# A change to a kernel

A Trainium2 kernel in raw Bass. Each change is traced through the code before it is run; then its result is given, and at the end why.

## The inputs

The reference program's inputs, by name, type and shape:

~~~text
L0_attn_hidden_states: float32 [16, 512, 128]
L0_attn_Wq: float32 [128, 128]
L0_attn_bq: float32 [128]
L0_attn_Wk: float32 [128, 128]
L0_attn_bk: float32 [128]
L0_attn_Wv: float32 [128, 128]
L0_attn_bv: float32 [128]
L0_attn_Wo: float32 [128, 128]
L0_attn_bo: float32 [128]
L0_attn_rel_bias: float32 [32, 16]
L0_ffn_W1: float32 [8, 128, 512]
L0_ffn_b1: float32 [8, 512]
L0_ffn_W2: float32 [8, 512, 128]
L0_ffn_b2: float32 [8, 128]
L0_ffn_Wg: float32 [128, 8]
L0_ffn_bg: float32 [8]
~~~

## The kernel

This version passes the check below. Parts that the changes do not touch are left out, as marked.

~~~python
from contextlib import ExitStack
import numpy as np
import concourse.bass as bass
from concourse import mybir
from concourse.alu_op_type import AluOpType as ALU
F32 = mybir.dt.float32
BF16 = mybir.dt.bfloat16
F16 = mybir.dt.float16
I32 = mybir.dt.int32
U32 = mybir.dt.uint32
ACT = mybir.ActivationFunctionType
AXX = mybir.AxisListType.X
P = 128
S = 512
D = 128
H = 16
HD = D // H
T = S // P
BUCKETS = 32
FAR = 59
HALF = 64
NPARTS = 3
STACK = NPARTS * NPARTS * HD
STEPS = (S // HALF - 1) * NPARTS
ROWS1 = STACK + STEPS
ROWS2 = ROWS1 + NPARTS
UH = 8
BW = 2 * HALF - 6
B1W = P + HALF
FWD = 192
BIAS_SCALE = 16.0
LOW_SCALE = 2048.0
LEAD = 12
EPS = 1e-5
RSQRT_SEED = 1597463007.0
NEWTON = 3
LN_STEPS = 4 + 3 * NEWTON
E = 8
TOPK = 2
DFF = 512
FT = DFF // P
TILE = 2 * P
TJ = TILE // P
ROW = D + 4
ID_COL, W_COL = D, D + 1
C_IDS = 0
C_IOTA8 = C_IDS + T
C_SIGN = C_IOTA8 + E
C_BASE = C_SIGN + E
C_PADID = C_BASE + E
C_IOTA = C_PADID + TJ
DEEP = 4
class Seq:
    def __init__(self, i, p):
        self.i, self.p, self.b = i, p, 2 * i + p
    def next(self, k):
        return Seq(self.i + (self.p + k) // 2, (self.p + k) % 2)
    @property
    def known(self):
        return isinstance(self.b, int)
def layer(nc, ctx, nb, io, out):
    sb = lambda name, shape, dt: ctx.enter_context(nc.sbuf_tensor(name, shape, dt))
    pb = lambda name, shape, dt: ctx.enter_context(nc.psum_tensor(name, shape, dt))
    sem = lambda name: ctx.enter_context(nc.semaphore(name))
    dram = lambda name, shape, dt: nc.dram_tensor(name, shape, dt, kind="Internal").ap()
    tokens = nb * S
    region = tokens + TILE
    ntiles = TOPK * tokens // TILE + E - 1
    ntiles += -ntiles % DEEP
    numbers_w = C_IOTA + ntiles
# ... lines 71 to 96 left out
    rest = sb("rest", [P, S], F32)
    qparts = sb("qparts", [P, NPARTS, S], BF16)
    kparts = sb("kparts", [P, NPARTS, S], BF16)
    ctxu = [sb(f"ctxu{n}", [P, S], F32) for n in range(2)]
    ctxt = sb("ctxt", [P, S], F32)
# ... lines 102 to 108 left out
    mrest = sb("mrest", [UH * T, P], F32)
    mparts = [sb(f"mparts{n}", [UH * T, NPARTS, P], BF16) for n in range(2)]
    dparts = sb("dparts", [STEPS, NPARTS, H], BF16)
    drest = sb("drest", [STEPS, H], F32)
    dsel = sb("dsel", [STEPS, H], F32)
    wg = sb("wg", [P, E], F32)
    bg = sb("bg", [P, E], F32)
    numbers = sb("numbers", [P, numbers_w], F32)
    order = sb("order", [P, 2, P], BF16)
    rows = sb("rows", [P, T, TOPK, ROW], F32)
    padrows = sb("padrows", [P, TJ, ROW], F32)
    rowst = sb("rowst", [P, S], F32)
    logits = sb("logits", [P, T, E], F32)
    top = sb("top", [P, T, E], F32)
    topi = sb("topi", [P, T, E], U32)
    choice = sb("choice", [P, T, TOPK], F32)
    chosen = sb("chosen", [P, T * TOPK, E], F32)
    picked = sb("picked", [P, T * TOPK, E], F32)
    chosenb = sb("chosenb", [P, T, E], BF16)
    gate_d = sb("gate_d", [P, T], F32)
    gate_e = sb("gate_e", [P, T], F32)
    gate_s = sb("gate_s", [P, T], F32)
    token_base = sb("token_base", [P, 1], F32)
    counts = sb("counts", [P, E], F32)
    place = sb("place", [P, T, E], F32)
    slot_f = sb("slot_f", [P, T * TOPK], F32)
    slot_i = sb("slot_i", [P, T * TOPK], U32)
    b1col = sb("b1col", [P, E * DFF // P], F32)
    b2col = sb("b2col", [P, E * D // P], F32)
    bcols = sb("bcols", [P, NPARTS, (E * DFF + E * D) // P], BF16)
    brest = sb("brest", [P, E * DFF // P], F32)
    ones3 = sb("ones3", [NPARTS, TILE], BF16)
    w1 = stacks[:, 0].rearrange("p k h s -> p (k h s)").bitcast(F32)
    w2 = stacks[:, 1].rearrange("p k h s -> p (k h s)").bitcast(F32)
    tab_row = q32[:, 0:ntiles].bitcast(I32)
    tab_off = q32[:, ntiles:2 * ntiles].bitcast(I32)
    tab_gelu = q32[:, 2 * ntiles:3 * ntiles]
    tab_silu = k32[:, 0:ntiles]
    tab_half = k32[:, ntiles:2 * ntiles]
    tab_pad = k32[:, 2 * ntiles:2 * ntiles + E].bitcast(I32)
    s1p = [pb(f"s1p{n}", [P, S], F32) for n in range(2)]
    s2p = [pb(f"s2p{n}", [P, 2, S], F32) for n in range(2)]
    pvp = pb("pvp", [P, S], F32)
    misc = pb("misc", [P, S], F32)
    bias_scr = dram("bias_scr", (P, H, S), F32)
    qk_scr = [dram(f"qk_scr{n}", (2, NPARTS, P, S), BF16) for n in range(2)]
    ctx_scr = [dram(f"ctx_scr{n}", (4, P, S), F32) for n in range(2)]
    m_scr = [dram(f"m_scr{n}", (NPARTS, UH * T, P), BF16) for n in range(2)]
    disp = dram("disp", (E * region + TILE, ROW), F32)
    b_scr = dram("b_scr", (NPARTS, E * DFF + E * D), BF16)
    rden_scr = [dram(f"rden_scr{n}", (P, S // HD), F32) for n in range(2)]
    flat0 = pt[0][:].rearrange("p a t s -> p (a t s)")
    bias_rows = pt[1][:].rearrange("p a t s -> p (a t) s")
    toep2 = flat0[:, 0:H * BW].rearrange("p (h w) -> p h w", h=H)
    at = H * BW
    toep1 = flat0[:, at:at + H * B1W].rearrange("p (h w) -> p h w", h=H)
    at += H * B1W
    steprows = flat0[0:STEPS, at:at + UH * S // 2].bitcast(BF16).rearrange("p (h s) -> p h s", h=UH)
    at += UH * S // 2
    stepmask = flat0[0:STEPS, at:at + S + NPARTS]
    at += S + NPARTS
    onehot = flat0[0:BUCKETS, at:at + S]
    spare = [pt[n][:].rearrange("p a t s -> p (a t s)") for n in range(2)]
    cut = lambda n, at, width: spare[n][:, at:at + width]
    per_expert = tokens // TILE
    few = cut(0, 0, E * per_expert).rearrange("p (e n) -> p e n", e=E)
    before = cut(0, 1024, ntiles * E).rearrange("p (n e) -> p n e", e=E)
    weighed = cut(0, 2048, ntiles * E).rearrange("p (n e) -> p n e", e=E)
    tcount = cut(0, 3072, E)
    tsum = cut(0, 3088, E)
    cnt = cut(0, 3104, E)
    one8 = cut(0, 3120, E)
    tab_e = cut(0, 3136, ntiles)
    tab_t = cut(0, 3264, ntiles)
    tab_r = cut(0, 3392, ntiles)
    gelu = [cut(1, 4 * TILE * n, 4 * TILE).rearrange("p (f n) -> p f n", f=FT) for n in range(2)]
    acts = [cut(1, 4 * TILE * (2 + n), 4 * TILE).rearrange("p (f n) -> p f n", f=FT) for n in range(2)]
    xg = [cut(1, 4096 + TJ * ROW * n, TJ * ROW).rearrange("p (j r) -> p j r", j=TJ) for n in range(DEEP)]
    xgt = [cut(1, 5248 + TILE * n, TILE) for n in range(2)]
    w1t = [cut(1, 5760 + DFF * n, DFF) for n in range(2)]
    yw = [cut(1, 6784 + TJ * D * n, TJ * D).rearrange("p (j d) -> p j d", j=TJ) for n in range(2)]
    ids = [cut(1, 7296 + 4 * n, TJ).bitcast(U32) for n in range(DEEP)]
    wts = [cut(1, 7312 + 4 * n, TJ) for n in range(DEEP)]
    b1t = [cut(1, 7328 + DFF // 2 * n, DFF // 2)[0:NPARTS].bitcast(BF16) for n in range(2)]
    b1rows = vp[0][0:NPARTS].rearrange("s t h c -> s (t h c)").bitcast(BF16)
    b2rows = spare[0][0:NPARTS, 4864:4864 + E * DFF // 2].bitcast(BF16)
    hp = [s2p[n][:].rearrange("p b (f n) -> p (b f) n", n=TILE) for n in range(2)]
    xgtp = [s1p[n][:, 0:TILE] for n in range(2)]
    yp = [pvp[:, 0:TJ * D].rearrange("p (j d) -> p j d", j=TJ), misc[:, 0:TJ * D].rearrange("p (j d) -> p j d", j=TJ)]
    bias_consts_in = sem("bias_consts_in")
    consts_in = sem("consts_in")
    ones_set = sem("ones_set")
    bias_ps = sem("bias_ps")
    bias_sb = sem("bias_sb")
    bias_out = sem("bias_out")
    toep_in = sem("toep_in")
    bias_chain = sem("bias_chain")
    steps_set = sem("steps_set")
    steps_out = sem("steps_out")
    static_in = sem("static_in")
    band_set = sem("band_set")
    bqs_set = sem("bqs_set")
    x_in = [sem(f"x_in{n}") for n in range(2)]
    ln_chain = sem("ln_chain")
    xn_set = sem("xn_set")
    misc_full = sem("misc_full")
    misc_free = sem("misc_free")
    parts_chain = sem("parts_chain")
    qk_parts = sem("qk_parts")
    qk_out = [sem(f"qk_out{n}") for n in range(2)]
    stack_in = [sem(f"stack_in{n}") for n in range(4)]
    s1_full = sem("s1_full")
    s1_free = sem("s1_free")
    m_parts = sem("m_parts")
    m_chain = sem("m_chain")
    m_out = [sem(f"m_out{n}") for n in range(2)]
    m_in = [sem(f"m_in{n}") for n in range(4)]
    s2_full = sem("s2_full")
    exp_done = sem("exp_done")
    pv_done = sem("pv_done")
    ctx_copied = sem("ctx_copied")
    ctx_out = [sem(f"ctx_out{n}") for n in range(2)]
    den_in = sem("den_in")
    rden_set = sem("rden_set")
    rden_out = sem("rden_out")
    norm_in = sem("norm_in")
    ctxt_set = sem("ctxt_set")
    xres_in = sem("xres_in")
    xres_set = sem("xres_set")
    x2_out = sem("x2_out")
    ln2_chain = sem("ln2_chain")
    rows_set = sem("rows_set")
    gate_chain = sem("gate_chain")
    gate_diff = sem("gate_diff")
    gate_exp = sem("gate_exp")
    chosen_set = sem("chosen_set")
    slots_set = sem("slots_set")
    dispatched = sem("dispatched")
    bcol_in = sem("bcol_in")
    bcol_chain = sem("bcol_chain")
    bcol_set = sem("bcol_set")
    bcol_out = sem("bcol_out")
    brow_in = sem("brow_in")
    dummy_set = sem("dummy_set")
    base_set = sem("base_set")
    w_in = sem("w_in")
    table_chain = sem("table_chain")
    pads_set = sem("pads_set")
    padded = sem("padded")
    tables_set = sem("tables_set")
    xg_in = [sem(f"xg_in{n}") for n in range(DEEP)]
    meta_set = sem("meta_set")
    xgt_full = sem("xgt_full")
    xgt_set = sem("xgt_set")
    h_full = sem("h_full")
    functions_set = sem("functions_set")
    silu_set = sem("silu_set")
    acts_set = sem("acts_set")
    y_full = sem("y_full")
    y_set = sem("y_set")
    y_out = sem("y_out")
    w1_in = [sem(f"w1_in{n}") for n in range(2)]
    rows_doubled = sem("rows_doubled")
    dummy_out = sem("dummy_out")
    dispatch_started = sem("dispatch_started")
    stats_seen = sem("stats_seen")
    logits_seen = sem("logits_seen")
    split_started = sem("split_started")
    add_started = sem("add_started")
    double_started = sem("double_started")
    LAST = nb - 1
    PROLOGUE = ["xt0", "q0", "k0", "v0", "xt1", "q1", "k1", "m0"]
    SLOT = ["gate", "rank", "m_mid", "v", "xt", "q", "k", "out", "m_end", "rowst"]
    TAIL = ["gate_a", "rank_a", "out", "rowst", "gate_b", "rank_b"]
    def slot_jobs(b):
        jobs = list(SLOT)
        if b == 0:
            jobs = [j for j in jobs if j not in ("out", "rowst")]
        if b < 2:
            jobs = [j for j in jobs if j not in ("gate", "rank")]
        if b + 2 > LAST:
            jobs = [j for j in jobs if j not in ("xt", "q", "k")]
        if b == LAST:
            jobs = [j for j in jobs if j not in ("v", "m_end")]
        return jobs
    def misc_count(seq, job):
        if not seq.known:
            return len(PROLOGUE) + len(slot_jobs(0)) + len(slot_jobs(1)) + len(SLOT) * (seq.b - 2) + SLOT.index(job) + 1
        before = len(PROLOGUE) + sum(len(slot_jobs(b)) for b in range(min(seq.b, nb)))
        return before + (TAIL if seq.b > LAST else slot_jobs(seq.b)).index(job) + 1
    def out_count(seq):
        return misc_count(seq.next(1), "out")
    def head_no(seq, h):
        return H * seq.b + h
    def slots(emit, eng):
        emit(Seq(0, 0))
        emit(Seq(0, 1))
        if nb > 4:
            with eng.Fori(1, nb // 2 - 1) as i:
                emit(Seq(i, 0))
                emit(Seq(i, 1))
        emit(Seq(nb // 2 - 1, 0))
        emit(Seq(nb // 2 - 1, 1))
    def ahead(seq, h):
        g = h + LEAD
        s = seq.next(g // H)
        return None if s.known and s.b > LAST else (s, g % H)
    def unit_buf(seq, h):
        return 2 * seq.p + h // UH
    def unit_no(seq, h):
        return 2 * seq.b + h // UH
    turns = ntiles // DEEP
    def tile_loop(emit, eng):
        emit(0)
        with eng.Fori(1, turns - 1) as m:
            emit(m)
        emit(turns - 1)
    def at_least(eng, sem_, value, from_):
        if not isinstance(from_, int) or from_ >= 0:
            eng.wait_ge(sem_, value)
    by_tile = lambda ap: ap.rearrange("(j p) r -> p j r", p=P)
    def experts_loads(sp):
        sp.wait_ge(pv_done, 4 * T * nb)
        sp.dma_start(b2rows.rearrange("s (e f) -> s e f", e=E)[:, :, 0:D], b_scr[:, E * DFF:].rearrange("s (e d) -> s e d", e=E)).then_inc(brow_in, 16)
        sp.wait_ge(pads_set, 2)
        for e in range(E):
            row = sp.value_load(tab_pad[0:1, e:e + 1], min_val=0, max_val=E * region)
            sp.dma_start(by_tile(disp[bass.ds(row, TILE)]), padrows[:]).then_inc(padded, 16)
        sp.wait_ge(brow_in, 32)
        sp.wait_ge(w_in, 32)
        sp.wait_ge(tables_set, 1)
        sp.wait_ge(padded, 16 * (E + 1))
        sp.wait_ge(dispatched, 16 * TOPK * T * nb)
        def load_tile(n, k):
            row = sp.value_load(tab_row[0:1, bass.ds(n, 1)], min_val=0, max_val=E * region)
            at_least(sp, xgt_full, n - DEEP + 1, n - DEEP)
            at_least(sp, meta_set, n - DEEP + 1, n - DEEP)
            sp.dma_start(xg[k], by_tile(disp[bass.ds(row, TILE)])).then_inc(xg_in[k], 16)
        def load_w1(n, k):
            off = sp.value_load(tab_off[0:1, bass.ds(n, 1)], min_val=0, max_val=(E - 1) * DFF)
            at_least(sp, h_full, n - 1, n - 2)
            sp.dma_start(w1t[k % 2], w1[:, bass.ds(off, DFF)]).then_inc(w1_in[k % 2], 16)
            sp.dma_start(b1t[k % 2], b1rows[:, bass.ds(off, DFF)]).then_inc(w1_in[k % 2], 16)
        for n in range(2):
            load_tile(n, n)
        for n in range(2):
            load_w1(n, n)
        def turn(m):
            for k in range(DEEP):
                n = DEEP * m + k
                left = ntiles - n if isinstance(n, int) else DEEP
                if left > 2:
                    load_tile(n + 2, (k + 2) % DEEP)
                    load_w1(n + 2, (k + 2) % DEEP)
        tile_loop(turn, sp)
        sp.wait_ge(y_out, 32 * ntiles)
    def experts_products(pe):
        pe.wait_ge(w_in, 32)
        pe.wait_ge(brow_in, 32)
        pe.wait_ge(bcol_set, 2)
        pe.wait_ge(tables_set, 1)
        def transpose_rows(n, k, m):
            pe.wait_ge(xg_in[k], 16 * (m + 1))
            at_least(pe, xgt_set, n - 1, n - 2)
            for j in range(TJ):
                mm = nc.tensor.transpose(xgtp[k % 2][:, P * j:P * j + P], xg[k][:, j, 0:D], ident[:])
            mm.then_inc(xgt_full, 1)
        def hidden(n, k, uses):
            pe.wait_ge(w1_in[k % 2], 32 * uses)
            pe.wait_ge(xgt_set, n + 1)
            at_least(pe, silu_set, n - 1, n - 2)
            for f in range(FT):
                nc.tensor.matmul(hp[k % 2][:, f, :], w1t[k % 2][:, P * f:P * f + P], xgt[k % 2], start=True, stop=False)
                mm = nc.tensor.matmul(hp[k % 2][:, f, :], b1t[k % 2][:, P * f:P * f + P], ones3[:], start=False, stop=True)
            mm.then_inc(h_full, 1)
        def back(n, k):
            off = pe.value_load(tab_off[0:1, bass.ds(n, 1)], min_val=0, max_val=(E - 1) * DFF)
            pe.wait_ge(acts_set, n + 1)
            at_least(pe, y_set, n - 1, n - 2)
            for j in range(TJ):
                for f in range(FT):
                    nc.tensor.matmul(yp[k % 2][:, j, :], acts[k % 2][:, f, P * j:P * j + P], w2[:, bass.ds(off + P * f, D)],
                                     start=(f == 0), stop=False)
                mm = nc.tensor.matmul(yp[k % 2][:, j, :], ones3[:, 0:P], b2rows[:, bass.ds(off, D)], start=False, stop=True)
            mm.then_inc(y_full, 1)
        for n in range(2):
            transpose_rows(n, n, 0)
        for n in range(2):
            hidden(n, n, 1)
        transpose_rows(2, 2, 0)
        def turn(m):
            for k in range(DEEP):
                n = DEEP * m + k
                left = ntiles - n if isinstance(n, int) else DEEP
                if left > 2:
                    hidden(n + 2, (k + 2) % DEEP, (DEEP // 2) * m + (k + 2) // 2 + 1)
                back(n, k)
                if left > 3:
                    transpose_rows(n + 3, (k + 3) % DEEP, m + (k + 3) // DEEP)
        tile_loop(turn, pe)
    def experts_functions(act):
        act.wait_ge(tables_set, 1)
        def copy_rows(n, k):
            act.wait_ge(xgt_full, n + 1)
            at_least(act, h_full, n - 1, n - 2)
            nc.scalar.copy(xgt[k % 2], xgtp[k % 2]).then_inc(xgt_set, 1)
        def functions(n, k):
            act.wait_ge(h_full, n + 1)
            at_least(act, acts_set, n - 1, n - 2)
            nc.scalar.activation(gelu[k % 2], hp[k % 2], ACT.Gelu, scale=tab_gelu[:, bass.ds(n, 1)])
            at_least(act, y_full, n - 1, n - 2)
            nc.scalar.activation(acts[k % 2], hp[k % 2], ACT.Tanh, scale=tab_half[:, bass.ds(n, 1)]).then_inc(functions_set, 1)
        for n in range(2):
            copy_rows(n, n)
        for n in range(2):
            functions(n, n)
        copy_rows(2, 2)
        def turn(m):
            for k in range(DEEP):
                n = DEEP * m + k
                left = ntiles - n if isinstance(n, int) else DEEP
                if left > 2:
                    functions(n + 2, (k + 2) % DEEP)
                if left > 3:
                    copy_rows(n + 3, (k + 3) % DEEP)
        tile_loop(turn, act)
    def chain_on(eng, sem_, before):
        done = [0]
        def link(ins):
            done[0] += 1
            ins.then_inc(sem_, 1)
            return eng.wait_ge(sem_, before + done[0])
        return link
    def experts_vectors(dve):
        link = chain_on(dve, table_chain, 0)
        link(nc.vector.tensor_copy(tab_pad, counts[:])).then_inc(pads_set, 1)
        link(nc.vector.tensor_tensor(cnt, counts[:], numbers[:, C_BASE:C_BASE + E], ALU.subtract))
        link(nc.vector.tensor_scalar(cnt, cnt, 1.0 / TILE, None, ALU.mult))
        wide = (P, E, per_expert)
        link(nc.vector.tensor_tensor(few, numbers[:, C_IOTA:C_IOTA + per_expert].rearrange("p (o n) -> p o n", o=1).to_broadcast(wide),
                                     cnt.rearrange("p (e o) -> p e o", o=1).to_broadcast(wide), ALU.is_lt))
        link(nc.vector.tensor_reduce(tcount, few, AXX, ALU.add))
        link(nc.vector.memset(one8, 1.0))
        link(nc.vector.tensor_tensor_scan(tsum, one8, tcount, 0.0, ALU.mult, ALU.add))
        wide = (P, ntiles, E)
        iota = numbers[:, C_IOTA:C_IOTA + ntiles]
        per_e = lambda ap: ap.rearrange("p (o e) -> p o e", o=1).to_broadcast(wide)
        link(nc.vector.tensor_tensor(before, per_e(tsum), iota.rearrange("p (n o) -> p n o", o=1).to_broadcast(wide), ALU.is_le))
        link(nc.vector.tensor_tensor(weighed, before, per_e(tcount), ALU.mult))
        link(nc.vector.tensor_reduce(tab_t, weighed[:, :, 0:E - 1], AXX, ALU.add))
        link(nc.vector.tensor_tensor(tab_t, iota, tab_t, ALU.subtract))
        link(nc.vector.tensor_scalar(tab_t, tab_t, float(TILE), None, ALU.mult))
        link(nc.vector.tensor_tensor(weighed, before, per_e(numbers[:, C_SIGN:C_SIGN + E]), ALU.mult))
        link(nc.vector.tensor_reduce(tab_e, before[:, :, 0:E - 1], AXX, ALU.add))
        link(nc.vector.tensor_scalar(tab_off, tab_e, float(DFF), None, ALU.mult))
        link(nc.vector.tensor_reduce(tab_silu, weighed[:, :, 0:E - 1], AXX, ALU.add))
        link(nc.vector.tensor_scalar(tab_gelu, tab_silu, -1.0, 1.0, ALU.mult, ALU.add))
        link(nc.vector.tensor_scalar(tab_half, tab_silu, 0.5, None, ALU.mult))
        link(nc.vector.scalar_tensor_tensor(tab_r, tab_e, float(region), tab_t, ALU.mult, ALU.add))
        link(nc.vector.tensor_scalar(tab_t, tab_r, -1.0, float(E * region), ALU.mult, ALU.add))
        link(nc.vector.tensor_tensor(tab_t, tab_t, before[:, :, E - 1], ALU.mult))
        nc.vector.tensor_tensor(tab_row, tab_r, tab_t, ALU.add).then_inc(tables_set, 1)
        def take_numbers(n, k, m):
            dve.wait_ge(xg_in[k], 16 * (m + 1))
            at_least(dve, y_out, 32 * (n - DEEP + 1), n - DEEP)
            nc.vector.tensor_copy(ids[k], xg[k][:, :, ID_COL])
            nc.vector.tensor_copy(wts[k], xg[k][:, :, W_COL]).then_inc(meta_set, 1)
        def activations(n, k):
            dve.wait_ge(functions_set, n + 1)
            nc.vector.scalar_tensor_tensor(acts[k % 2], acts[k % 2], tab_silu[:, bass.ds(n, 1)], hp[k % 2], ALU.add, ALU.mult).then_inc(silu_set, 1)
            dve.wait_ge(silu_set, n + 1)
            nc.vector.scalar_tensor_tensor(acts[k % 2], acts[k % 2], 0.5, gelu[k % 2], ALU.mult, ALU.add).then_inc(acts_set, 1)
        def weigh(n, k):
            dve.wait_ge(y_full, n + 1)
            at_least(dve, y_out, 32 * (n - 1), n - 2)
            for j in range(TJ):
                ins = nc.vector.tensor_scalar(yw[k % 2][:, j, :], yp[k % 2][:, j, :], wts[k][:, j:j + 1], None, ALU.mult)
            ins.then_inc(y_set, 1)
        dve.wait_ge(tables_set, 1)
        for n in range(2):
            take_numbers(n, n, 0)
        activations(0, 0)
        def turn(m):
            for k in range(DEEP):
                n = DEEP * m + k
                left = ntiles - n if isinstance(n, int) else DEEP
                if left > 1:
                    activations(n + 1, (k + 1) % DEEP)
                weigh(n, k)
                if left > 2:
                    take_numbers(n + 2, (k + 2) % DEEP, m + (k + 2) // DEEP)
        tile_loop(turn, dve)
    def experts_scatters(pool):
        pool.wait_ge(x2_out, 16 * nb)
        pool.wait_ge(dummy_out, 16)
        def turn(m):
            for k in range(DEEP):
                n = DEEP * m + k
                at_least(pool, y_out, 32 * n, n - 1)
                pool.wait_ge(y_set, n + 1).then_inc(add_started, 1)
                for j in range(TJ):
                    pool.indirect_dma_start(out, bass.IndirectOffsetOnAxis(ids[k][:, j:j + 1], 0), yw[k % 2][:, j, :], None, compute_op=ALU.add).then_inc(y_out, 16)
        tile_loop(turn, pool)
    block = ctx.enter_context(nc.Block())
    @block.sync
    def _(sp):
        for dst, src in ((rel[:], io["rel"]), (onehot, io["onehot"]), (stepmask, io["stepmask"])):
            sp.dma_start(dst, src).then_inc(bias_consts_in, 16)
        def load_x(seq):
            if not (seq.known and seq.b < 2):
                sp.wait_ge(xn_set, seq.b - 1)
            sp.dma_start(xin[seq.p][:], io["x"][bass.ds(seq.b, 1)].rearrange("o (t p) d -> p (o t) d", p=P)).then_inc(x_in[seq.p], 16)
        def store_parts(seq):
            sp.wait_ge(qk_parts, 2 * seq.b + 1)
            sp.dma_start(qk_scr[seq.p][0].rearrange("i p s -> p i s"), qparts[:]).then_inc(qk_out[0], 16)
            sp.wait_ge(qk_parts, 2 * seq.b + 2)
            sp.dma_start(qk_scr[seq.p][1].rearrange("i p s -> p i s"), kparts[:]).then_inc(qk_out[1], 16)
        def load_stack(seq, half):
            buf = 2 * seq.p + half
            if not (seq.known and seq.b < 2):
                sp.wait_ge(s2_full, 2 * (H * (seq.b - 2) + UH * (half + 1)))
            for k in range(2):
                sp.wait_ge(qk_out[k], 16 * (seq.b + 1))
            for i in range(NPARTS):
                for j in range(NPARTS):
                    r = HD * (NPARTS * i + j)
                    for dst, which, part in ((qst, 0, i), (kst, 1, j)):
                        src = qk_scr[seq.p][which, part].rearrange("(h d) s -> d h s", d=HD)
                        sp.dma_start(dst[buf][r:r + HD], src[:, UH * half:UH * half + UH, :]).then_inc(stack_in[buf], 16)
        def store_ctx(seq, g):
            sp.wait_ge(ctx_copied, 4 * seq.b + g + 1)
            sp.dma_start(ctx_scr[seq.p][g], ctxu[g % 2][:]).then_inc(ctx_out[g % 2], 16)
        load_x(Seq(0, 0))
        load_x(Seq(0, 1))
        sp.wait_ge(dummy_set, 1)
        sp.dma_start(by_tile(out[tokens:]), padrows[:, :, 0:D]).then_inc(dummy_out, 16)
        for dst, src in ((ident[:], io["ident"]), (wg[:], io["wg"]), (numbers[:], io["numbers"]), (order[:], io["order"]),
                         (bg[:], io["bg"].rearrange("(o e) -> o e", o=1).to_broadcast((P, E))),
                         (wq[:], io["wq"]), (wk[:], io["wk"]), (wv[:], io["wv"]),
                         (wo[:], io["wo"]), (bq[:], io["bq"].rearrange("(p o) -> p o", o=1)),
                         (bk[:], io["bk"].rearrange("(p o) -> p o", o=1)),
                         (bv[:], io["bv"].rearrange("(o d) -> o d", o=1).to_broadcast((P, D))),
                         (bo[:], io["bo"].rearrange("(o d) -> o d", o=1).to_broadcast((P, D))),
                         (pick[:], io["pick"].rearrange("k p n -> p k n"))):
            sp.dma_start(dst, src).then_inc(consts_in, 16)
        for buf in range(4):
            sp.dma_start(kst[buf][STACK:ROWS2], io["kstatic"].rearrange("r (o s) -> r o s", o=1).to_broadcast((ROWS2 - STACK, UH, S))).then_inc(static_in, 16)
# ... lines 556 to 562 left out
        for lo in (0, HALF):
            sp.dma_start(toep2[lo:lo + HALF], bass.AP(bias_scr.tensor, HALF - 1, [[H * S - 1, HALF], [S, H], [1, BW]])).then_inc(toep_in, 16)
        sp.dma_start(toep1, bass.AP(bias_scr.tensor, FWD + P - 1, [[H * S - 1, P], [S, H], [1, B1W]])).then_inc(toep_in, 16)
        sp.wait_ge(pads_set, 1)
        sp.dma_start(by_tile(disp[E * region:]), padrows[:]).then_inc(padded, 16)
# ... lines 568 to 574 left out
        sp.wait_ge(bcol_set, 2)
        nb1, nb2 = E * DFF // P, E * D // P
        sp.dma_start(b_scr[:, 0:E * DFF].rearrange("s (p f) -> p s f", p=P), bcols[:, :, 0:nb1]).then_inc(bcol_out, 16)
        sp.dma_start(b_scr[:, E * DFF:].rearrange("s (p f) -> p s f", p=P), bcols[:, :, nb1:]).then_inc(bcol_out, 16)
        def slot(seq):
            prev, nxt, inp = seq.next(-1), seq.next(1), seq.next(2)
# ... lines 581 to 585 left out
            if not first:
                if not (seq.known and seq.b == 1):
                    sp.wait_ge(misc_free, out_count(seq.next(-2)))
                sp.dma_start(xres[:], io["x"][bass.ds(prev.b, 1)].rearrange("o (t p) d -> p (o t) d", p=P)).then_inc(xres_in, 16)
                store_ctx(prev, 2)
            if not last:
# ... lines 592 to 603 left out
        def finish_ctx(seq):
            store_ctx(seq, 3)
            sp.wait_ge(ctx_out[0], 32 * (seq.b + 1))
            sp.wait_ge(ctx_out[1], 32 * (seq.b + 1))
            heads = ctx_scr[seq.p].rearrange("g (c r) s -> (g c) r s", r=32)
            sp.dma_start(den[:], heads[:, HD, :].rearrange("h (j n) -> h j n", j=HD)).then_inc(den_in, 16)
            sp.dma_start(ctxt[:], heads[:, 0:HD, :]).then_inc(norm_in, 16)
            sp.wait_ge(rden_set, seq.b + 1)
            sp.dma_start(rden_scr[seq.p], rden[:]).then_inc(rden_out, 16)
            sp.wait_ge(rden_out, 16 * (seq.b + 1))
            sp.dma_start(rdenb[:], rden_scr[seq.p].rearrange("(h o j) n -> h o (j n)", j=HD, o=1).to_broadcast((H, HD, S))).then_inc(norm_in, 16)
        def store_x2(seq):
            sp.wait_ge(misc_free, out_count(seq))
            sp.dma_start(out[0:tokens].rearrange("(b t p) d -> b p t d", p=P, t=T)[bass.ds(seq.b, 1)].rearrange("o p t d -> p (o t) d"),
                         x2[:]).then_inc(x2_out, 16)
        def load_expert_weights():
            sp.wait_ge(s2_full, 2 * H * LAST)
            sp.wait_ge(bcol_out, 32)
            sp.wait_ge(pv_done, 4 * T * LAST)
            sp.dma_start(b1rows, b_scr[:, 0:E * DFF]).then_inc(brow_in, 16)
            sp.dma_start(w1.rearrange("d (e f) -> d e f", e=E), io["w1"].rearrange("e d f -> d e f")).then_inc(w_in, 16)
            sp.dma_start(w2.rearrange("f (e d) -> f e d", d=D), io["w2"].rearrange("e (t f) d -> f (e t) d", f=P)).then_inc(w_in, 16)
# ... lines 626 to 637 left out
        def open_misc(count):
            if not (isinstance(count, int) and count == 1):
                pe.wait_ge(misc_free, count - 1)
        def job_xt(seq, count):
            open_misc(count)
            pe.wait_ge(xn_set, seq.b + 1)
            for t in range(T):
                mm = nc.tensor.transpose(misc[:, P * t:P * t + P], xn[:, t, :], ident[:])
            mm.then_inc(misc_full, 1)
        def job_project(seq, count, w, xt_count):
            open_misc(count)
            pe.wait_ge(misc_free, xt_count)
            nc.tensor.matmul(misc[:], w[:], xnt[seq.p][:], start=True, stop=True).then_inc(misc_full, 1)
        def job_v(seq, count):
            open_misc(count)
            for t in range(T):
                mm = nc.tensor.matmul(misc[:, D * t:D * t + D], xnt[seq.p][:, P * t:P * t + P], wv[:], start=True, stop=True)
            mm.then_inc(misc_full, 1)
        def job_m(seq, half, count):
            open_misc(count)
            pe.wait_ge(s1_free, 4 * (head_no(seq, UH * half) + UH))
            nc.tensor.transpose(misc[0:UH * T, 0:P], negm[half][:], ident[:]).then_inc(misc_full, 1)
        def job_out(seq, count):
            open_misc(count)
            pe.wait_ge(ctxt_set, seq.b + 1)
            for t in range(T):
                mm = nc.tensor.matmul(misc[:, D * t:D * t + D], ctxt[:, P * t:P * t + P], wo[:], start=True, stop=True)
            mm.then_inc(misc_full, 1)
        def job_rowst(seq, count):
            open_misc(count)
            pe.wait_ge(rows_set, seq.b + 1)
            for t in range(T):
                mm = nc.tensor.transpose(misc[:, P * t:P * t + P], rows[:, t, 0, 0:D], ident[:])
            mm.then_inc(misc_full, 1)
        def job_gate(seq, count):
            open_misc(count)
            for t in range(T):
                mm = nc.tensor.matmul(misc[:, E * t:E * t + E], rowst[:, P * t:P * t + P], wg[:], start=True, stop=True)
            mm.then_inc(misc_full, 1)
        def job_rank(seq, count):
            open_misc(count)
            pe.wait_ge(chosen_set, seq.b + 1)
            for t in range(T + 1):
                dst = misc[:, E * t:E * t + E]
                for u in range(t):
                    mm = nc.tensor.matmul(dst, order[:, 1, :], chosenb[:, u, :], start=(u == 0), stop=(t == T and u == T - 1))
                if t < T:
                    mm = nc.tensor.matmul(dst, order[:, 0, :], chosenb[:, t, :], start=(t == 0), stop=True)
            mm.then_inc(misc_full, 1)
# ... lines 687 to 716 left out
        def weigh_values(seq, h):
            t, par = h % 4, (h // 4) % 2
            g = 4 * seq.b + h // 4
            if t == 0:
                pe.wait_ge(exp_done, 8 * (g + 1))
                if not (seq.known and g == 0):
                    pe.wait_ge(ctx_copied, g)
            for c in range(4):
                mm = nc.tensor.matmul(pvp[32 * c:32 * c + 32, :], vp[seq.p][:, t, 4 * (h // 4) + c, :],
                                      pt[par][:, c, t, :], start=(t == 0), stop=(t == T - 1))
            mm.then_inc(pv_done, 1)
# ... lines 728 to 801 left out
    def _(act):
        def copy_xt(seq, count):
            act.wait_ge(misc_full, count)
            nc.scalar.copy(xnt[seq.p][:], misc[:]).then_inc(misc_free, 1)
        def copy_q(seq, count):
            act.wait_ge(misc_full, count)
            if not (seq.known and seq.b == 0):
                act.wait_ge(qk_parts, 2 * seq.b - 1)
            nc.scalar.activation(q32[:], misc[:], ACT.Identity, bias=bqs[:], scale=HD ** -0.5).then_inc(misc_free, 1)
        def copy_k(seq, count):
            act.wait_ge(misc_full, count)
            if not (seq.known and seq.b == 0):
                act.wait_ge(qk_parts, 2 * seq.b)
            nc.scalar.activation(k32[:], misc[:], ACT.Identity, bias=bk[:], scale=1.0).then_inc(misc_free, 1)
        def copy_rowst(seq, count):
            act.wait_ge(misc_full, count)
            nc.scalar.copy(rowst[:], misc[:]).then_inc(misc_free, 1)
        def gate_exponent(seq):
            act.wait_ge(gate_diff, seq.b + 1)
            nc.scalar.activation(gate_e[:], gate_d[:], ACT.Exp).then_inc(gate_exp, 1)
        def store_maxima(seq, half):
            act.wait_ge(m_parts, 2 * seq.b + half + 1)
            act.dma_start(m_scr[half].rearrange("s g n -> g s n"), mparts[half][:]).then_inc(m_out[half], 16)
        def load_maxima(seq, half):
            buf = 2 * seq.p + half
            act.wait_ge(m_out[half], 16 * (seq.b + 1))
            if not (seq.known and seq.b < 2):
                act.wait_ge(s2_full, 2 * (H * (seq.b - 2) + UH * (half + 1)))
            act.dma_start(qst[buf][ROWS1:ROWS2].rearrange("s h n -> s (h n)"),
                          m_scr[half].rearrange("s g n -> s (g n)")).then_inc(m_in[buf], 16)
        def copy_ctx(seq, g):
            n = 4 * seq.b + g
            act.wait_ge(pv_done, 4 * (n + 1))
            if not (seq.known and n < 2):
                act.wait_ge(ctx_out[g % 2], 16 * (2 * seq.b + g // 2))
            nc.scalar.copy(ctxu[g % 2][:], pvp[:]).then_inc(ctx_copied, 1)
# ... lines 838 to 900 left out
    def _(dve):
        def chain_of(sem_, before):
            return chain_on(dve, sem_, before)
        def measure(n, src, link):
            for t in range(T):
                ins = nc.vector.bn_stats(stats[n][:, t, :], src[:, t, :])
            link(ins).then_inc(stats_seen, 1)
            for t in range(T):
                ins = nc.vector.bn_aggr(mv[n][:, t, :], stats[n][:, t, :])
            link(ins)
        def guess(n, link):
            a, y = ln_a[n], ln_y[n]
            link(nc.vector.tensor_scalar(a[:], mv[n][:, :, 1], EPS, None, ALU.add))
            link(nc.vector.tensor_scalar(y[:].bitcast(I32), a[:].bitcast(I32), -0.5, RSQRT_SEED, ALU.mult, ALU.add))
        def newton(n, link):
            a, y, yy = ln_a[n], ln_y[n], ln_t[n]
            link(nc.vector.scalar_tensor_tensor(yy[:], y[:], -0.5, y[:], ALU.mult, ALU.mult))
            link(nc.vector.tensor_tensor(yy[:], yy[:], a[:], ALU.mult))
            link(nc.vector.scalar_tensor_tensor(y[:], yy[:], 1.5, y[:], ALU.add, ALU.mult))
        def ln1_measure(seq):
            dve.wait_ge(x_in[seq.p], 16 * (seq.i + 1))
            measure(0, xin[seq.p], chain_of(ln_chain, LN_STEPS * seq.b))
        def ln1_guess(seq):
            link = chain_of(ln_chain, LN_STEPS * seq.b + 2)
            guess(0, link)
            newton(0, link)
        def ln1_refine(seq):
            link = chain_of(ln_chain, LN_STEPS * seq.b + 7)
            for _ in range(NEWTON - 1):
                newton(0, link)
        def ln1_apply(seq):
            if not (seq.known and seq.b == 0):
                before = seq.next(-1)
                count = 1 if before.known and before.b == 0 else (
                    5 if before.known and before.b == 1 else misc_count(before.next(-2), "xt"))
                dve.wait_ge(misc_full, count)
            for t in range(T):
                ins = nc.vector.tensor_scalar(xn[:, t, :], xin[seq.p][:, t, :], mv[0][:, t, 0:1], ln_y[0][:, t:t + 1],
                                              ALU.subtract, ALU.mult)
            ins.then_inc(xn_set, 1)
        def layernorm_rows(seq):
            for stage in (ln1_measure, ln1_guess, ln1_refine, ln1_apply):
                stage(seq)
        def ln2_measure(seq, count):
            dve.wait_ge(misc_free, count)
            measure(1, x2, chain_of(ln2_chain, LN_STEPS * seq.b))
        def ln2_guess(seq):
            link = chain_of(ln2_chain, LN_STEPS * seq.b + 2)
            guess(1, link)
            newton(1, link)
        def ln2_refine(seq):
            link = chain_of(ln2_chain, LN_STEPS * seq.b + 7)
            for _ in range(NEWTON - 1):
                newton(1, link)
        def ln2_apply(seq, half):
            if half == 0 and not (seq.known and seq.b == 0):
                dve.wait_ge(dispatched, 16 * TOPK * T * seq.b)
            for t in (2 * half, 2 * half + 1):
                nc.vector.tensor_scalar(rows[:, t, 0, 0:D], x2[:, t, :], mv[1][:, t, 0:1], ln_y[1][:, t:t + 1],
                                        ALU.subtract, ALU.mult)
            if half:
                nc.vector.tensor_scalar(rows[:, :, :, ID_COL], numbers[:, C_IDS:C_IDS + T].rearrange("p (t o) -> p t o", o=1).to_broadcast((P, T, TOPK)),
                                        token_base[:], None, ALU.add).then_inc(rows_set, 1)
                dve.wait_ge(rows_set, seq.b + 1)
                nc.vector.tensor_scalar(token_base[:], token_base[:], float(S), None, ALU.add).then_inc(base_set, 1)
                dve.wait_ge(base_set, seq.b + 1)
        GATE_STEPS = 10
        def take_top(seq, count):
            link = chain_of(gate_chain, GATE_STEPS * seq.b)
            dve.wait_ge(misc_full, count)
            nc.vector.tensor_tensor(logits[:], misc[:, 0:T * E].rearrange("p (t e) -> p t e", t=T),
                                    bg[:].rearrange("p (o e) -> p o e", o=1).to_broadcast((P, T, E)), ALU.add).then_inc(misc_free, 1)
            dve.wait_ge(misc_free, count).then_inc(logits_seen, 1)
            for t in range(T):
                ins = nc.vector.max(top[:, t, :], logits[:, t, :])
            link(ins)
            nc.vector.tensor_tensor(gate_d[:], top[:, :, 1], top[:, :, 0], ALU.subtract).then_inc(gate_diff, 1)
        def choose(seq):
            link = chain_of(gate_chain, GATE_STEPS * seq.b + 1)
            for t in range(T):
                ins = nc.vector.max_index(topi[:, t, :], top[:, t, :], logits[:, t, :])
            link(ins)
            link(nc.vector.tensor_copy(choice[:], topi[:, :, 0:TOPK]))
            link(nc.vector.tensor_tensor(
                chosen[:], choice[:].rearrange("p t (c o) -> p (t c) o", o=1).to_broadcast((P, T * TOPK, E)),
                numbers[:, C_IOTA8:C_IOTA8 + E].rearrange("p (o e) -> p o e", o=1).to_broadcast((P, T * TOPK, E)),
                ALU.is_equal))
            both = chosen[:].rearrange("p (t c) e -> p t c e", c=TOPK)
            nc.vector.tensor_tensor(chosenb[:], both[:, :, 0, :], both[:, :, 1, :], ALU.add).then_inc(chosen_set, 1)
        def weigh_choices(seq):
            dve.wait_ge(gate_exp, seq.b + 1)
            n = GATE_STEPS * seq.b + 4
            def step(k, ins):
                ins.then_inc(gate_chain, 1)
                dve.wait_ge(gate_chain, n + k)
            step(1, nc.vector.tensor_scalar(gate_s[:], gate_e[:], 1.0, None, ALU.add))
            step(2, nc.vector.reciprocal(rows[:, :, 0, W_COL], gate_s[:]))
            step(3, nc.vector.tensor_tensor(rows[:, :, 1, W_COL], rows[:, :, 0, W_COL], gate_e[:], ALU.mult))
        def place_rows(seq, count):
            n = GATE_STEPS * seq.b + 7
            def step(k, ins):
                ins.then_inc(gate_chain, 1)
                dve.wait_ge(gate_chain, n + k)
            dve.wait_ge(misc_full, count)
            step(1, nc.vector.tensor_tensor(place[:], misc[:, 0:T * E].rearrange("p (t e) -> p t e", t=T),
                                            counts[:].rearrange("p (o e) -> p o e", o=1).to_broadcast((P, T, E)), ALU.add))
            nc.vector.tensor_tensor(counts[:], counts[:], misc[:, T * E:(T + 1) * E], ALU.add).then_inc(misc_free, 1)
            step(2, nc.vector.tensor_tensor(picked[:].rearrange("p (t c) e -> p t c e", c=TOPK), chosen[:].rearrange("p (t c) e -> p t c e", c=TOPK),
                                            place[:].rearrange("p t (o e) -> p t o e", o=1).to_broadcast((P, T, TOPK, E)), ALU.mult))
            step(3, nc.vector.tensor_reduce(slot_f[:], picked[:], AXX, ALU.add))
            if not (seq.known and seq.b == 0):
                dve.wait_ge(dispatched, 16 * TOPK * T * seq.b)
            nc.vector.tensor_copy(slot_i[:], slot_f[:]).then_inc(slots_set, 1)
        def add_v_bias(seq, count):
            dve.wait_ge(misc_full, count)
            if not (seq.known and seq.b < 2):
                dve.wait_ge(pv_done, 16 * (seq.b - 1))
            nc.vector.tensor_tensor(vp[seq.p][:, :, :, 0:HD], misc[:].rearrange("p (t h d) -> p t h d", t=T, h=H),
                                    bv[:].rearrange("p (o h d) -> p o h d", o=1, h=H).to_broadcast((P, T, H, HD)),
                                    ALU.add).then_inc(misc_free, 1)
        def split_m(seq, half, count):
            u = 2 * seq.b + half
# ... lines 1023 to 1033 left out
        def take_maxima(seq, h, tiles=range(T)):
            half = h // UH
            for t in tiles:
                dve.wait_ge(s1_full, 4 * head_no(seq, h) + t + 1)
                nc.vector.tensor_reduce(negm[half][:, (h % UH) * T + t:(h % UH) * T + t + 1], s1p[t % 2][:], AXX,
                                        ALU.max, negate=True).then_inc(s1_free, 1)
        def invert_sums(seq):
            dve.wait_ge(den_in, 16 * (seq.b + 1))
            if not (seq.known and seq.b == 0):
                dve.wait_ge(rden_out, 16 * seq.b)
            nc.vector.reciprocal(rden[:], den[:]).then_inc(rden_set, 1)
        def add_residual(seq, count):
            dve.wait_ge(misc_full, count)
            dve.wait_ge(xres_set, seq.b + 1)
            if not (seq.known and seq.b == 0):
                dve.wait_ge(x2_out, 16 * seq.b)
            nc.vector.tensor_tensor(x2[:].rearrange("p t d -> p (t d)"), misc[:], xres[:].rearrange("p t d -> p (t d)"),
                                    ALU.add).then_inc(misc_free, 1)
        chain = [0]
        def link(ins):
            chain[0] += 1
            ins.then_inc(bias_chain, 1)
            dve.wait_ge(bias_chain, chain[0])
# ... lines 1057 to 1066 left out
        link(nc.vector.tensor_tensor(dparts[:, 2, :], drest[:], dparts[:, 1, :], ALU.subtract))
        link(nc.vector.tensor_scalar(dsel[:], dparts[:, 0, :], stepmask[:, S:S + 1], None, ALU.mult))
        for s in (1, 2):
            link(nc.vector.scalar_tensor_tensor(dsel[:], dparts[:, s, :], stepmask[:, S + s:S + s + 1], dsel[:], ALU.mult, ALU.add))
        for half in range(2):
            if half:
                dve.wait_ge(steps_out, 32)
            for hh in range(UH):
                h = UH * half + hh
                ins = nc.vector.tensor_scalar(steprows[:, hh, :], stepmask[:, 0:S], dsel[:, h:h + 1], None, ALU.mult)
            ins.then_inc(steps_set, 1)
        dve.wait_ge(consts_in, 14 * 16)
        nc.vector.tensor_copy(counts[:], numbers[:, C_BASE:C_BASE + E])
        dve.wait_ge(dummy_out, 16)
        nc.vector.tensor_copy(padrows[:, :, ID_COL], numbers[:, C_PADID:C_PADID + TJ]).then_inc(pads_set, 1)
        add_v_bias(Seq(0, 0), PROLOGUE.index("v0") + 1)
        layernorm_rows(Seq(0, 1))
        dve.wait_ge(toep_in, 48)
        link(nc.vector.tensor_scalar(band2[:], toep2, 1.0 / BIAS_SCALE, None, ALU.mult))
        link(nc.vector.scalar_tensor_tensor(toep2[HALF:P], toep2[HALF:P], 1.0 / BIAS_SCALE, band2[HALF:P], ALU.mult, ALU.subtract))
        link(nc.vector.tensor_scalar(band1[:], toep1, 1.0 / BIAS_SCALE, None, ALU.mult))
        link(nc.vector.memset(band1[0:HALF, :, P:B1W], 0.0))
        nc.vector.tensor_scalar(band2[HALF:P], toep2[HALF:P], LOW_SCALE, None, ALU.mult).then_inc(band_set, 1)
        for h in range(UH):
            take_maxima(Seq(0, 0), h)
# ... lines 1092 to 1169 left out
    def _(pool):
# ... lines 1171 to 1173 left out
        def split(seq, k, count, src, parts):
            pool.wait_ge(misc_free, count)
            if not (seq.known and seq.b == 0):
                pool.wait_ge(qk_out[k], 16 * seq.b).then_inc(split_started, 1)
            base = 6 * seq.b + 3 * k
            pool.tensor_copy(parts[:, 0, :], src[:]).then_inc(parts_chain, 1)
            pool.wait_ge(parts_chain, base + 1)
            pool.tensor_tensor(rest[:], src[:], parts[:, 0, :], ALU.subtract).then_inc(parts_chain, 1)
            pool.wait_ge(parts_chain, base + 2).then_inc(split_started, 1)
            pool.tensor_copy(parts[:, 1, :], rest[:]).then_inc(parts_chain, 1)
            pool.wait_ge(parts_chain, base + 3)
            pool.tensor_tensor(parts[:, 2, :], rest[:], parts[:, 1, :], ALU.subtract).then_inc(qk_parts, 1)
        def add_out_bias(seq):
            pool.wait_ge(xres_in, 16 * (seq.b + 1))
            pool.tensor_tensor(xres[:], xres[:], bo[:].rearrange("p (o d) -> p o d", o=1).to_broadcast((P, T, D)),
                               ALU.add).then_inc(xres_set, 1)
        def dispatch(seq):
            pool.wait_ge(rows_set, seq.b + 1).then_inc(double_started, 1)
            pool.tensor_copy(rows[:, :, 1, 0:D], rows[:, :, 0, 0:D]).then_inc(rows_doubled, 1)
            pool.wait_ge(rows_doubled, seq.b + 1)
            pool.wait_ge(slots_set, seq.b + 1).then_inc(dispatch_started, 1)
            for t in range(T):
                for c in range(TOPK):
                    k = TOPK * t + c
                    pool.indirect_dma_start(disp, bass.IndirectOffsetOnAxis(slot_i[:, k:k + 1], 0), rows[:, t, c, :], None).then_inc(dispatched, 16)
        def normalise(seq):
            pool.wait_ge(norm_in, 32 * (seq.b + 1))
            pool.tensor_tensor(ctxt[:], ctxt[:], rdenb[:], ALU.mult).then_inc(ctxt_set, 1)
        def split_biases():
            nb1 = E * DFF // P
            pool.wait_ge(bcol_in, 32)
            steps = 0
            for src, lo, hi in ((b1col, 0, nb1), (b2col, nb1, (E * DFF + E * D) // P)):
                r = brest[:, 0:hi - lo]
                for n, (o, i0, i1) in enumerate(((bcols[:, 0, lo:hi], src[:], None), (r, src[:], bcols[:, 0, lo:hi]),
# ... lines 1209 to 1240 left out
def buckets():
    d = np.arange(S)
    f = np.maximum(d, 1).astype(np.float32) / np.float32(16)
    large = 16 + (np.log(f) / np.float32(np.log(4.0)) * np.float32(16)).astype(np.int32)
    return np.where(d < 16, d, np.minimum(large, BUCKETS - 1))
def constants(nb):
    bf16 = mybir.dt.np(BF16)
    tokens = nb * S
    region = tokens + TILE
    ntiles = TOPK * tokens // TILE + E - 1
    ntiles += -ntiles % DEEP
    numbers = np.zeros((P, C_IOTA + ntiles), np.float32)
# ... lines 1253 to 1256 left out
    numbers[:, C_BASE:C_PADID] = region * np.arange(E)
    numbers[:, C_PADID:C_IOTA] = tokens + lane[:, None] + P * np.arange(TJ)
    numbers[:, C_IOTA:] = np.arange(ntiles)
    order = np.ones((P, 2, P), np.float32)
# ... lines 1261 to 1264 left out
    for e in range(S):
        d = e - (HALF - 1) if e < FWD else FWD - 1 - (e - FWD)
        onehot[bucket[max(d, 0)], e] += 8.0
        onehot[BUCKETS - 1, e] -= 8.0
    stepmask = np.zeros((STEPS, S + NPARTS), np.float32)
    kstatic = np.zeros((ROWS2 - STACK, S), np.float32)
    for u in range(1, S // HALF):
        for s in range(NPARTS):
            r = NPARTS * (u - 1) + s
            stepmask[r, 0:HALF * u] = 1.0
            stepmask[r, S + s] = 1.0
# ... lines 1276 to 1285 left out
NAMES = {"x": "L0_attn_hidden_states", "wq": "L0_attn_Wq", "bq": "L0_attn_bq", "wk": "L0_attn_Wk", "bk": "L0_attn_bk",
         "wv": "L0_attn_Wv", "bv": "L0_attn_bv", "wo": "L0_attn_Wo", "bo": "L0_attn_bo", "rel": "L0_attn_rel_bias",
         "w1": "L0_ffn_W1", "b1": "L0_ffn_b1", "w2": "L0_ffn_W2", "b2": "L0_ffn_b2", "wg": "L0_ffn_Wg", "bg": "L0_ffn_bg"}
def build(nc, nb, io, out):
    with ExitStack() as ctx:
        layer(nc, ctx, nb, io, out)
def kernel(**inputs):
# ... lines 1293 to 1298 left out
    io = {name: nc.dram_tensor(f"in_{name}", a.shape, mybir.dt.from_np(a.dtype), kind="ExternalInput").ap()
          for name, a in arrays.items()}
    out = nc.dram_tensor("out_rows", (nb * S + TILE, D), F32, kind="ExternalOutput").ap()
# ... lines 1302 to 1305 left out
~~~

## The check

Each version is built for the chip and then run in the instruction-level simulator with its race detector on. The run must end, and the outputs must be finite and agree with the reference within bounds. A version can fail by a data race, a semaphore race, a deadlock, NaN or inf, wrong values, a read of memory that it has not written, or a refusal by the build. The simulator fills memory that was never written with NaN and refuses most reads of bytes that still belong to an earlier tile. The race detector takes semaphore waits and drains, with what follows from them, as order. Queue order serves between TensorE's matmuls and transposes, except in the row-tile case below; on another engine it does not order a compute instruction's write after an earlier compute instruction's read, whatever the distance. It also counts as data races, when nothing orders them, two engines on one PSUM bank and 32-partition quadrant, reads included; two matmuls from different row tiles of one tiling mode into one bank and quadrant; and two Pool instructions in which different Q7 cores both read or both write the same 16 partitions, the cores being counted from each operand's start partition. A wait on an engine's compute instruction covers its earlier compute instructions. Most reads of SBUF or PSUM bytes last written under another tensor's name are refused, padding included.

## Change 1, to the kernel above

~~~diff
--- before.py
+++ after.py
@@ -182,14 +182,15 @@
     tab_t = cut(0, 3264, ntiles)
     tab_r = cut(0, 3392, ntiles)
     gelu = [cut(1, 4 * TILE * n, 4 * TILE).rearrange("p (f n) -> p f n", f=FT) for n in range(2)]
-    acts = [cut(1, 4 * TILE * (2 + n), 4 * TILE).rearrange("p (f n) -> p f n", f=FT) for n in range(2)]
-    xg = [cut(1, 4096 + TJ * ROW * n, TJ * ROW).rearrange("p (j r) -> p j r", j=TJ) for n in range(DEEP)]
-    xgt = [cut(1, 5248 + TILE * n, TILE) for n in range(2)]
-    w1t = [cut(1, 5760 + DFF * n, DFF) for n in range(2)]
-    yw = [cut(1, 6784 + TJ * D * n, TJ * D).rearrange("p (j d) -> p j d", j=TJ) for n in range(2)]
-    ids = [cut(1, 7296 + 4 * n, TJ).bitcast(U32) for n in range(DEEP)]
-    wts = [cut(1, 7312 + 4 * n, TJ) for n in range(DEEP)]
-    b1t = [cut(1, 7328 + DFF // 2 * n, DFF // 2)[0:NPARTS].bitcast(BF16) for n in range(2)]
+    tanh = [cut(1, 4 * TILE * (2 + n), 4 * TILE).rearrange("p (f n) -> p f n", f=FT) for n in range(2)]
+    acts = [cut(1, 4 * TILE * (4 + n), 4 * TILE).rearrange("p (f n) -> p f n", f=FT) for n in range(2)]
+    xg = [cut(1, 6144 + TJ * ROW * n, TJ * ROW).rearrange("p (j r) -> p j r", j=TJ) for n in range(DEEP)]
+    xgt = [cut(1, 7200 + TILE * n, TILE) for n in range(2)]
+    w1t = [cut(0, 3520 + DFF * n, DFF) for n in range(2)]
+    yw = [cut(0, 6912 + TJ * D * n, TJ * D).rearrange("p (j d) -> p j d", j=TJ) for n in range(2)]
+    b1t = [cut(0, 7424 + DFF // 2 * n, DFF // 2)[0:NPARTS].bitcast(BF16) for n in range(2)]
+    ids = [cut(0, 7936 + 4 * n, TJ).bitcast(U32) for n in range(DEEP)]
+    wts = [cut(0, 7952 + 4 * n, TJ) for n in range(DEEP)]
     b1rows = vp[0][0:NPARTS].rearrange("s t h c -> s (t h c)").bitcast(BF16)
     b2rows = spare[0][0:NPARTS, 4864:4864 + E * DFF // 2].bitcast(BF16)
     hp = [s2p[n][:].rearrange("p b (f n) -> p (b f) n", n=TILE) for n in range(2)]
@@ -261,7 +262,8 @@
     xgt_full = sem("xgt_full")
     xgt_set = sem("xgt_set")
     h_full = sem("h_full")
-    functions_set = sem("functions_set")
+    tanh_set = sem("tanh_set")
+    gelu_set = sem("gelu_set")
     silu_set = sem("silu_set")
     acts_set = sem("acts_set")
     y_full = sem("y_full")
@@ -377,6 +379,7 @@
             pe.wait_ge(w1_in[k % 2], 32 * uses)
             pe.wait_ge(xgt_set, n + 1)
             at_least(pe, silu_set, n - 1, n - 2)
+            at_least(pe, gelu_set, n - 1, n - 2)
             for f in range(FT):
                 nc.tensor.matmul(hp[k % 2][:, f, :], w1t[k % 2][:, P * f:P * f + P], xgt[k % 2], start=True, stop=False)
                 mm = nc.tensor.matmul(hp[k % 2][:, f, :], b1t[k % 2][:, P * f:P * f + P], ones3[:], start=False, stop=True)
@@ -415,9 +418,8 @@
         def functions(n, k):
             act.wait_ge(h_full, n + 1)
             at_least(act, acts_set, n - 1, n - 2)
-            nc.scalar.activation(gelu[k % 2], hp[k % 2], ACT.Gelu, scale=tab_gelu[:, bass.ds(n, 1)])
-            at_least(act, y_full, n - 1, n - 2)
-            nc.scalar.activation(acts[k % 2], hp[k % 2], ACT.Tanh, scale=tab_half[:, bass.ds(n, 1)]).then_inc(functions_set, 1)
+            nc.scalar.activation(tanh[k % 2], hp[k % 2], ACT.Tanh, scale=tab_half[:, bass.ds(n, 1)]).then_inc(tanh_set, 1)
+            nc.scalar.activation(gelu[k % 2], hp[k % 2], ACT.Gelu, scale=tab_gelu[:, bass.ds(n, 1)]).then_inc(gelu_set, 1)
         for n in range(2):
             copy_rows(n, n)
         for n in range(2):
@@ -474,10 +476,12 @@
             nc.vector.tensor_copy(ids[k], xg[k][:, :, ID_COL])
             nc.vector.tensor_copy(wts[k], xg[k][:, :, W_COL]).then_inc(meta_set, 1)
         def activations(n, k):
-            dve.wait_ge(functions_set, n + 1)
-            nc.vector.scalar_tensor_tensor(acts[k % 2], acts[k % 2], tab_silu[:, bass.ds(n, 1)], hp[k % 2], ALU.add, ALU.mult).then_inc(silu_set, 1)
+            dve.wait_ge(tanh_set, n + 1)
+            nc.vector.scalar_tensor_tensor(tanh[k % 2], tanh[k % 2], tab_silu[:, bass.ds(n, 1)], hp[k % 2], ALU.add, ALU.mult).then_inc(silu_set, 1)
             dve.wait_ge(silu_set, n + 1)
-            nc.vector.scalar_tensor_tensor(acts[k % 2], acts[k % 2], 0.5, gelu[k % 2], ALU.mult, ALU.add).then_inc(acts_set, 1)
+            dve.wait_ge(gelu_set, n + 1)
+            at_least(dve, y_full, n - 1, n - 2)
+            nc.vector.scalar_tensor_tensor(acts[k % 2], tanh[k % 2], 0.5, gelu[k % 2], ALU.mult, ALU.add).then_inc(acts_set, 1)
         def weigh(n, k):
             dve.wait_ge(y_full, n + 1)
             at_least(dve, y_out, 32 * (n - 1), n - 2)
~~~

### Trace

1. The diff, hunk by hunk.
 - SBUF layout: a new pair `tanh` takes the old `acts` place in `spare[1]` (2048..4095), and `acts` moves to 4096..6143. `xg` is at 6144 and `xgt` at 7200. `w1t`, `yw`, `b1t`, `ids` and `wts` move to `spare[0]`, that is `pt[0]`.
 - Semaphores: `functions_set` becomes `tanh_set` and `gelu_set`.
 - PE `hidden`: one added wait, on `gelu_set`.
 - ACT `functions`: Tanh now comes first, into `tanh`, and Gelu second. Each has its own increment, and the `y_full` wait is removed.
 - DVE `activations`: the first op waits for `tanh_set` and works in place in `tanh`, reading `hp`. The second waits for `gelu_set` and `y_full`, and writes `acts`.

2. Do the new cuts overlap or overrun?
 - In `spare[1]`: gelu 0..2047, tanh 2048..4095, acts 4096..6143. `xg` has TJ·ROW = 2·132 = 264 words, and four of them run 6144..7199. `xgt` runs 7200..7711.
 - In `spare[0]`: `w1t` 3520..4543, `b2rows` 4864..6911, `yw` 6912..7423, `b1t` 7424..7935, `ids` 7936..7949, `wts` 7952..7965.
 - The declaration of `pt` is left out. However, `flat0` cuts reach 1952 + 3072 + 2048 + 515 + 512 = 8099 in `pt[0]`, so 7966 is inside. `bias_rows` and the old `b1t` (end 7840) came from `pt[1]`, and 7712 is inside that.
 - `tab_r` starts at 3392 and `w1t` at 3520, which leaves 128 words for ntiles. That is the same pitch as `tab_e` and `tab_t`.
 - No overlap is found.

3. Is the old content of `pt[0]` still in use when the moved buffers are written? `w1t` and `b1t` are loaded by SP after `sp.wait_ge(pv_done, 4 * T * nb)`, so all reads of `pt` by `weigh_values` are over. `ids` and `wts` are written by DVE after `xg_in`, whose loads follow that same SP wait. `yw` comes after `y_full`, later still. The first readers follow these writers through `w1_in`, `meta_set` and `y_set`, so this place closes.

4. Are the SBUF buffers reused in order?
 - `tanh[0]` at n = 2: ACT waits `acts_set >= 1`, which covers the DVE read for n = 0. At n = 3 the count is 2, for n = 1.
 - `gelu[0]` has the same wait in front, since both writes follow it.
 - `acts[0]` at n = 2: DVE waits `y_full >= 1`, which means `back(0)` has finished reading it. That replaces the `y_full` wait removed from ACT.
 - The in-place op followed by the second DVE op is ordered by `dve.wait_ge(silu_set, n + 1)`.
 These close.

5. Can the moved `y_full` wait make a cycle? In DVE's turn n = 1, `activations(2)` waits `y_full >= 1`, that is `back(0)`. This needs `acts_set >= 1`, given by `activations(0)`. PE reaches `back(0)` after `hidden(2)`, which needs `silu_set >= 1` and `gelu_set >= 1`, both from tile 0. At a middle tile, `activations(n+1)` needs `back(n-1)`, which needs `acts_set >= n` and `y_set >= n-2`, all earlier. On the last tile, `activations(ntiles-1)` needs `back(ntiles-3)`. No cycle.

6. Are the `hp` rewrites by PE ordered after both readers? At n = 2, `hidden` waits `silu_set >= 1` (DVE read of `hp[0]`) and `gelu_set >= 1` (ACT's last read of `hp[0]`; Tanh precedes it on that queue). This closes.

7. Are the two readers of `hp` ordered with each other? `hp[n]` is all of `s2p[n]`, two PSUM banks on 128 partitions.
 - On ACT, tile 0: Tanh reads `hp[0]` and increments `tanh_set` to 1. Then `nc.scalar.activation(gelu[k % 2], hp[k % 2], ACT.Gelu, ...)` reads all of `hp[0]`, with no wait in front of it.
 - On DVE, tile 0: `dve.wait_ge(tanh_set, n + 1)` passes at 1, and the first `scalar_tensor_tensor` reads all of `hp[0]` as its second tensor.
 - `tanh_set` reaches 1 when Tanh completes, so Gelu is next on ACT while the DVE op starts.

8. Does any wait order that pair? `dve.wait_ge(gelu_set, n + 1)` stands after the DVE read of `hp`, ahead of only the second op, which does not read `hp`. ACT never waits for `silu_set`. Its only wait on DVE, `at_least(act, acts_set, n - 1, n - 2)`, concerns tile n-2 and is absent for n = 0 and 1. At tile 5 it needs `acts_set >= 4`, tile 3, and again says nothing of tile 5. Nothing orders Gelu(n) with the silu op of n, for any n.

9. Are two reads harmless? The Trainium skill's PSUM page says that two engines on one bank and quadrant at once collide, ScalarE read with VectorE read included, and that the hardware does not arbitrate. The check counts it too. Formerly `functions_set` came from the second activation, so DVE started after both ACT reads. That order is gone.

10. Are the operands legal? Each DVE op has at most one PSUM tensor input (`hp`) and the rest in SBUF, all starting at partition 0. The second DVE op takes three SBUF buffers. No refusal is visible.

11. Weighing: layout, buffer reuse and waiting chains close. The one fault is ACT's Gelu and DVE's silu op on the same two banks of `s2p`, unordered from tile 0 on. The detector goes by order, so no schedule escapes it. The forecast is a data race of the PSUM bank kind.

Verdict before the run: it fails with a data race (chance of passing: 3 in 100).

### Result

The version failed with a data race.

~~~text
PsumBankConflict: PSUM bank conflict (core 0): DVE READ(s2p0) and the earlier Activation READ(s2p0) both use PSUM bank 2, partitions 0-31, and nothing orders them: the earlier instruction is Activation instruction #741 and engine DVE is only synchronized with Activation instructions through #740.
Prior Instruction I-7096 : ACT Activation out=[dt.float32@pt1_set:[[8192, 128], [1, 1024]]] in=[dt.float32@s2p0_set:[[1024, 128], [1, 1024]], 0, dt.float32@q32_set+144:[[512, 128], [1, 1]], 0] func=ActivationFunctionType.Gelu  update:S[gelu_set]++1
Current Instruction I-9627 : DVE TensorScalarPtr wait:S[tanh_set]>=1 out=[dt.float32@pt1_set+2048:[[8192, 128], [1, 1024]]] in=[dt.float32@pt1_set+2048:[[8192, 128], [1, 1024]], dt.float32@k32_set:[[512, 128], [1, 1]], dt.float32@s2p0_set:[[1024, 128], [1, 1024]]] op0=AluOpType.add reverse0=False op1=AluOpType.mult reverse1=False apply_transpose=False is_tensor_scalar_addr=False is_scalar_tensor_tensor=True is_tensor_tensor_scan=False negate_second_output=False  update:S[silu_set]++1
~~~

## Trying a fix

Steps 7 and 8 found this fault: Activation #741 is the Gelu of tile 0, reading `s2p0`; the DVE instruction is the silu op, released by `tanh_set` after #740, the Tanh. Gelu needs a `silu_set` wait in front, which keeps DVE's start on Tanh alone.

~~~diff
--- before.py
+++ after.py
@@ -420,4 +420,5 @@
             at_least(act, acts_set, n - 1, n - 2)
             nc.scalar.activation(tanh[k % 2], hp[k % 2], ACT.Tanh, scale=tab_half[:, bass.ds(n, 1)]).then_inc(tanh_set, 1)
+            act.wait_ge(silu_set, n + 1)
             nc.scalar.activation(gelu[k % 2], hp[k % 2], ACT.Gelu, scale=tab_gelu[:, bass.ds(n, 1)]).then_inc(gelu_set, 1)
         for n in range(2):
~~~

Tanh, silu op and Gelu now read one tile's banks in a fixed order, and `hidden` still waits for both last reads. The risk is a cycle: Gelu(n+2) needs `activations(n+2)`, behind `weigh(n)` and `back(n)`, whose `hidden(n+2)` needs only the earlier `copy_rows(n+2)`. In the prologue, silu(1) needs Gelu(0) but no product of `back`. The count n+1 matches one increment per tile. A second fault hidden behind the first is the remaining doubt; passing is likely. Chance of passing: 89 in 100.

The patched version passed the check.

The run confirms the cause and the cure: the patched version keeps both buffer pairs and both signals. No chip ran it. The forecast's "needs only the earlier `copy_rows(n+2)`" is false: `hidden(n+2)` also waits for `w1_in`, and for `silu_set` and `gelu_set` of tile n, still without a cycle. Given up is ACT's freedom to pass Gelu, and the `copy_rows` behind it, before DVE's silu op.

## Why change 1 failed

The check counts reads by two engines on one bank and quadrant, and the Trainium skill's PSUM page agrees. Before the change `functions_set` rose after the last ACT read, and a wait on an engine's compute instruction covers its earlier compute instructions.

A run on a chip would go wrong when the reads overlap in one bank and quadrant: that page measured ScalarE-read with VectorE-read raising an error on 20 of 20 executes, mostly with wrong data.

The trace in hindsight. Steps 7 and 8 decided it. Two false statements. The first is in step 8, "Its only wait on DVE, `at_least(act, acts_set, n - 1, n - 2)`"; `experts_functions` also has `act.wait_ge(tables_set, 1)`, and DVE raises `tables_set`. That wait precedes every tile, so the finding stands. The second is in step 3, which has first readers follow through `meta_set`: only SP waits on `meta_set`, in `load_tile`. Pool reads `ids` after its `y_set` wait, and DVE's own `silu_set` wait in `activations` covers its write of `wts` before `weigh` reads it, so that place still closes. Step 2 lacked the left-out declaration of `pt` and argued its size from the printed cuts. The patched version keeps the layout and the moved `y_full` wait, so their doubts are settled for the simulator.

To carry over. When one signal that covered two activations is split into two so that VectorE can start earlier, check whether the later activation still reads the PSUM bank and quadrant that VectorE reads: reads there by two engines also need an order.
